# A change to a kernel

A Trainium2 kernel in Tile. Each change is traced through the code before it is run; then its result is given, and at the end why.

## The kernel

This version passes the check below. Parts that the changes do not touch are left out, as marked.

~~~python
from contextlib import ExitStack
from itertools import count
import numpy as np
import concourse.bass as bass
import concourse.tile as tile
from concourse import mybir
from concourse._compat import with_exitstack
F32 = mybir.dt.float32
U32 = mybir.dt.uint32
AF = mybir.ActivationFunctionType
ALU = mybir.AluOpType
PSUM = bass.MemoryType.PSUM
DRAM = bass.MemoryType.DRAM
C = 64
HID = 192
PATCH = 8
MODES = 16
GROUPS = 32
EPS = 1e-5
def _patch_dft():
    p = PATCH
    h, w = np.meshgrid(np.arange(p), np.arange(p), indexing="ij")
    rows, pick = [], []
    for kw in range(p // 2 + 1):
        edge = kw in (0, p // 2)
        for kh in range(p // 2 + 1 if edge else p):
            ang = 2 * np.pi * (kh * h + kw * w) / p
            sel = np.zeros((p, p // 2 + 1))
            sel[kh, kw] += 0.5 if edge else 1.0
            if edge:
                sel[(-kh) % p, kw] += 0.5
            rows.append(np.cos(ang).ravel())
            pick.append(sel.ravel())
            if not (edge and kh in (0, p // 2)):
                rows.append(np.sin(ang).ravel())
                pick.append(sel.ravel())
    fwd = np.array(rows)
    inv = np.linalg.inv(fwd)
    pick = np.array(pick)
    twice = lambda m: np.concatenate([m, m], 0)
    return twice(fwd.T), twice(inv.T), twice(pick).T
def _fno_dft(H, W):
# ... lines 43 to 58 left out
def _constants(H, W):
    f_blk, b_blk, pick = _patch_dft()
    eh, ew, ei, iw = _fno_dft(H, W)
    grp = (np.arange(128) % C) // (C // GROUPS)
    avg = (grp[:, None] == grp[None, :]) / np.sum(grp == 0)
    half = np.arange(128) // C
    ones = half[:, None] == half[None, :]
    g32 = (np.arange(128) % 32) // (C // GROUPS)
    avg32 = (g32[:, None] == g32[None, :]) / np.sum(g32 == 0)
    chan = np.arange(128) % C
    sel32 = np.stack([np.arange(128)[:, None] + 32 * k == chan[None, :] for k in range(2)], 1)
    sel32[32:] = False
    out = {
        "c_ident": np.eye(128), "c_avg32": avg32, "c_sel32": sel32, "c_fdft": f_blk, "c_bdft": b_blk, "c_pick": pick, "c_avg": avg,
        "c_ones": ones, "c_eh": eh, "c_ew": ew, "c_ei": ei, "c_iw": iw,
    }
# ... lines 75 to 92 left out
    return {k: np.ascontiguousarray(v) for k, v in out.items()}
class _Net:
    def __init__(self, ctx, tc, a):
        self.tc, self.nc, self.a = tc, tc.nc, a
        self.B, _, self.H, self.W = a["x"].shape
        nc = self.nc
        cp = self.cp = ctx.enter_context(tc.tile_pool(name="const", bufs=1))
        self.sp = ctx.enter_context(tc.tile_pool(name="stat", bufs=2))
        dp = ctx.enter_context(tc.tile_pool(name="scratch", bufs=1, space=DRAM))
        self.xs = [
            [dp.tile([C, self.H, self.W], F32, tag=f"x{n}_{b}", name=f"x{n}_{b}") for b in range(self.B)]
            for n in (1, 2, 3)
        ]
        self.ident = self.load("c_ident")
        self.avg = self.load("c_avg")
        self.mhalf = cp.tile([128, 1], F32, name="mhalf")
        nc.vector.memset(self.mhalf, -0.5)
        self.r = [cp.tile([128, self.B], F32, name=f"r{n}") for n in range(4)]
        self.nb = [cp.tile([128, self.B], F32, name=f"nb{n}") for n in range(4)]
    def load(self, name, pool=None):
        src = self.a[name]
        t = (pool or self.cp).tile(list(src.shape), F32, name=f"sb_{name}")
        self.nc.sync.dma_start(t, src)
        return t
    def after(self, dma, ins):
        why = mybir.DependencyInfo(mybir.DependencyClass.Sync, mybir.DependencyReason.DATA)
        self.tc.add_manual_dep(dma.ins, ins.ins.name, why, reason="pace")
    def stats_tile(self, name, n):
        return self.sp.tile([128, n, 6], F32, tag=name.split("_")[0], name=name)
    def group_norm(self, n, b, bst, psum):
        nc, sp = self.nc, self.sp
        mv = sp.tile([128, 2], F32, tag="mv", name=f"mv{n}_{b}")
        nc.vector.bn_aggr(mv, bst.rearrange("p n s -> p (n s)"))
        ps = psum(f"gn{n}_{b}")
        nc.tensor.matmul(ps[:, 0:1], self.avg, mv[:, 0:1], start=True, stop=True)
        gm = sp.tile([128, 1], F32, tag="gm", name=f"gm{n}_{b}")
        nc.vector.tensor_copy(gm, ps[:, 0:1])
        d = sp.tile([128, 1], F32, tag="gd", name=f"gd{n}_{b}")
        nc.vector.tensor_sub(d, mv[:, 0:1], gm)
        q = sp.tile([128, 1], F32, tag="gq", name=f"gq{n}_{b}")
        nc.vector.scalar_tensor_tensor(q, d, d, mv[:, 1:2], ALU.mult, ALU.add)
        ps2 = psum(f"gv{n}_{b}")
        nc.tensor.matmul(ps2[:, 0:1], self.avg, q, start=True, stop=True)
        v = sp.tile([128, 1], F32, tag="gv", name=f"gvs{n}_{b}")
        nc.vector.tensor_scalar(v, ps2[:, 0:1], EPS, None, ALU.add)
        r, nb = self.r[n][:, b : b + 1], self.nb[n][:, b : b + 1]
        nc.gpsimd.tensor_tensor(r, v, self.mhalf, ALU.pow)
        nc.vector.scalar_tensor_tensor(nb, gm, -1.0, r, ALU.mult, ALU.mult)
    def group_norm32(self, n, b, bst, avg, sel, psum):
        nc, sp = self.nc, self.sp
        mv = sp.tile([128, 2, 2], F32, tag="mv2", name=f"mv{n}_{b}")
        for k in range(2):
            nc.vector.bn_aggr(mv[:, k, :], bst[:, k].rearrange("p n s -> p (n s)"))
        ps = psum(f"gn{n}_{b}")
        nc.tensor.matmul(ps[:, 0:2], avg, mv[:, :, 0], start=True, stop=True)
        rn = sp.tile([128, 2, 2], F32, tag="rn2", name=f"rn{n}_{b}")
        gm = sp.tile([128, 2], F32, tag="gm2", name=f"gm{n}_{b}")
        nc.vector.tensor_copy(gm, ps[:, 0:2])
        d = sp.tile([128, 2], F32, tag="gd2", name=f"gd{n}_{b}")
        nc.vector.tensor_sub(d, mv[:, :, 0], gm)
        nc.vector.tensor_mul(d, d, d)
        nc.vector.tensor_add(d, d, mv[:, :, 1])
        ps2 = psum(f"gv{n}_{b}")
        nc.tensor.matmul(ps2[:, 0:2], avg, d, start=True, stop=True)
        v = sp.tile([128, 2], F32, tag="gv2", name=f"gvs{n}_{b}")
        nc.vector.tensor_scalar(v, ps2[:, 0:2], EPS, None, ALU.add)
        for k in range(2):
            nc.gpsimd.tensor_tensor(rn[:, k, 0:1], v[:, k : k + 1], self.mhalf, ALU.pow)
        nc.vector.scalar_tensor_tensor(rn[:, :, 1], gm, -1.0, rn[:, :, 0], ALU.mult, ALU.mult)
        ps3 = psum(f"gr{n}_{b}")
        for k in range(2):
            nc.tensor.matmul(ps3[:, 0:2], sel[:, k, :], rn[:, k, :], start=(k == 0), stop=(k == 1))
        nc.vector.tensor_copy(self.r[n][:, b : b + 1], ps3[:, 0:1])
        nc.vector.tensor_copy(self.nb[n][:, b : b + 1], ps3[:, 1:2])
    def normalize(self, dst, src, n, b, p0=0, p1=128):
        self.nc.scalar.activation(
            dst, src, AF.Identity, bias=self.nb[n][p0:p1, b : b + 1], scale=self.r[n][p0:p1, b : b + 1]
        )
    def layer0(self, dst):
        with ExitStack() as ctx:
            self._layer0(ctx, dst)
    def _layer0(self, ctx, dst):
        tc, nc, a, B, H, W = self.tc, self.nc, self.a, self.B, self.H, self.W
        pool = lambda name, bufs, **k: ctx.enter_context(tc.tile_pool(name=name, bufs=bufs, **k))
        pp = pool("l0p", 1, space=PSUM)
        turn = count()
        def pair(name):
            return pp.tile([128, 2, 512], F32, tag=f"p{next(turn) % 4}", name=name)
        small = lambda name: pair(name)[:, 0, :]
        HW2 = W // 2
        NJ = H // 8
        NS = B * NJ
        Q = 32
        halves = [slice(0, C), slice(C, 128)]
        quarters = [slice(k * Q, (k + 1) * Q) for k in range(4)]
        src_t = a["x"].rearrange("b c (j s r) w -> b c j s r w", r=4, s=2)
        def input_stats(b, k, bst, p_st):
            t = p_st.tile([128, 4, W], F32, tag="st", name=f"st{b}_{k}")
            for s in range(2):
                nc.sync.dma_start(t[halves[s]], src_t[b, :, k, s])
            tf = t.rearrange("p r w -> p (r w)")
            n = 4 * W // 512
            for i in range(n):
                nc.vector.bn_stats(bst[:, k * n + i, :], tf[:, i * 512 : (i + 1) * 512])
        new_bst0 = lambda b: self.stats_tile(f"bst0_{b}", NJ * 4 * W // 512)
        with tc.tile_pool(name="l0i", bufs=12) as p_i:
            bst0 = new_bst0(0)
            for k in range(NJ):
                input_stats(0, k, bst0, p_i)
            self.group_norm(0, 0, bst0, small)
        cp = pool("l0c", 1)
        p_st, p_x, p_r, p_xn = pool("l0st", 1), pool("l0x", 2), pool("l0r", 3), pool("l0xn", 1)
# ... lines 205 to 208 left out
        wdw = self.load("w_dw", cp)
        ps = small("psf")
        nc.tensor.matmul(ps[:, :384], pick, filt, start=True, stop=True)
        flt = cp.tile([128, 1, 384], F32, name="flt")
        nc.vector.tensor_copy(flt[:, 0, :], ps[:, :384])
        win = cp.tile([128, 384], F32, name="win")
        for s in range(2):
            nc.sync.dma_start(win[halves[s]], a["w_in"])
        wout = cp.tile([128, 4, C], F32, name="wout")
        for k in range(4):
            nc.sync.dma_start(wout[quarters[k]], a["w_out"][0:128].rearrange("(g q) o -> q g o", q=Q))
        woutc = cp.tile([128, C], F32, name="woutc")
        for s in range(2):
            nc.sync.dma_start(woutc[halves[s]], a["w_out"][128:HID])
        eye = cp.tile([128, Q], F32, name="eye")
# ... lines 224 to 226 left out
        diag = cp.tile([128, 2, 9, Q], F32, name="diag")
        for t in range(2):
            for k in range(9):
                nc.vector.tensor_scalar(diag[:, t, k, :], eye, wdw[:, t, k : k + 1], None, ALU.mult)
        place = lambda t: divmod(t, NJ)
        exists = lambda t: 0 <= t < NS
        x0, xns, xT, xf, ups, yt, lt, vt, ht, rt, po, bst1, gt = ({} for _ in range(13))
        def load_x(t):
            b, j = place(t)
            x = x0[t] = p_x.tile([128, 8, HW2], F32, tag="x", name=f"x0_{t}")
            for s in range(2):
                nc.sync.dma_start(
                    x[halves[s]], a["x"][b, :, 8 * j : 8 * j + 8, s * HW2 : (s + 1) * HW2]
                )
        def rows_of(t):
            b, j = place(t)
            if j > 0:
                return [(b, 8 * j - 2, 0, 4)]
            parts = [(b - 1, H - 2, 0, 1)] if t > 0 else []
            return parts + ([(b, 0, 1, 4)] if t < NS else [])
        def load_r(t):
            r = rt[t] = p_r.tile([128, 4, 2, HW2], F32, tag="r", name=f"r0_{t}")
            for b, row, lo, hi in rows_of(t):
                for s in range(2):
                    nc.sync.dma_start(
                        r[halves[s], lo:hi].rearrange("p k r w -> p (k r) w"),
                        a["x"][b, :, row : row + 2 * (hi - lo), s * HW2 : (s + 1) * HW2],
                    )
        def normalize_x(t):
            if not exists(t):
                return
            xn = xns[t] = p_xn.tile([128, HW2 // 16, 2, 8, 8], F32, tag="xn", name=f"xn_{t}")
            self.normalize(
                xn.rearrange("p k n r w -> p r (k n) w"),
                x0.pop(t).rearrange("p r (m w) -> p r m w", w=8), 0, place(t)[0],
            )
        def transpose_x(t):
            xn = xns.pop(t)
            ps = pair(f"psT_{t}").rearrange("p z (k m) -> p (z k) m", m=128)
            for k in range(8):
                nc.tensor.transpose(ps[:, k, :], xn[:, k].rearrange("p n r w -> p (n r w)"), self.ident)
            xT[t] = p_T.tile([128, 8, 128], F32, tag="xT", name=f"xT_{t}")
            nc.scalar.copy(xT[t], ps)
        def transform_x(t):
            x = xT.pop(t)
            ps = pair(f"psF_{t}").rearrange("p n (k m) -> p n k m", m=C)
            for k in range(8):
                for n in range(2):
                    for s in range(2):
                        nc.tensor.matmul(
                            ps[halves[s], n, k], x[halves[n], k, halves[s]], fdft[halves[n]], start=True, stop=True
                        )
            xf[t] = p_f.tile([128, 2, 8, C], F32, tag="xf", name=f"xf_{t}")
            nc.scalar.copy(xf[t], ps)
        def expand(t, g, k):
            if k == 0:
                ups[t, g] = p_u.tile([128, 2, 4, 384], F32, tag="up", name=f"up_{t}_{g}")
            ps = pair(f"psu_{t}_{g}_{k}")
            for s in range(2):
                for n in range(2):
                    nc.tensor.matmul(
                        ps[halves[n], s, 0:384], xf[t][halves[s], n, 4 * g + k], win[halves[s]], start=True, stop=True
                    )
            nc.vector.tensor_mul(ups[t, g][:, :, k, :], ps[:, :, 0:384], flt.broadcast_to([128, 2, 384]))
        def new_y(t):
            ys = yt[t] = []
            for i in range(3):
                y = p_y.tile([128, 11, W + 2], F32, tag=f"y{i}", name=f"y{i}_{t}")
                nc.gpsimd.memset(y[:, :, 0 : W + 2 : W + 1], 0.0)
                if place(t)[1] == 0:
                    nc.gpsimd.memset(y[:, 0:3, 1 : W + 1], 0.0)
                ys.append(y)
        def copy_y(t):
            if place(t)[1] > 0:
                for y, z in zip(yt[t], yt[t - 1]):
                    nc.scalar.copy(y[:, 0:3, 1 : W + 1], z[:, 8:11, 1 : W + 1])
        def last_y(t):
            ls = lt[t] = []
            for i in range(3):
                y = p_l.tile([128, 4, W + 2], F32, tag=f"l{i}", name=f"l{i}_{t}")
                nc.gpsimd.memset(y[:, :, 0 : W + 2 : W + 1], 0.0)
                nc.gpsimd.memset(y[:, 3, 1 : W + 1], 0.0)
                nc.scalar.copy(y[:, 0:3, 1 : W + 1], yt[t - 1][i][:, 8:11, 1 : W + 1])
                ls.append(y)
        def invert(t, g, i):
            up = ups[t, g]
            ps = pair(f"psy_{t}_{g}_{i}").rearrange("p n (s r k w) -> p n s r k w", s=2, r=8, k=4)
            for s in range(2):
                for k in range(4):
                    for n in range(2):
                        for c in range(2):
                            nc.tensor.matmul(
                                ps[halves[c], n, s, :, k, :],
                                up[halves[n], s, k, i * 128 + c * C : i * 128 + (c + 1) * C],
                                bdft[halves[n]], start=True, stop=True,
                            )
            for s in range(2):
                w0 = 1 + s * HW2 + g * 64
                nc.scalar.copy(
                    yt[t][i][:, 3:11, w0 : w0 + 64].rearrange("p r (k n w) -> p n r k w", k=4, n=2), ps[:, :, s]
                )
        def chunks_of(t):
            return range(1) if t == NS else range(4)
        def rows_in(t, i, p, j, dy):
            y, r = (lt[t][i], dy) if j == 0 and t in lt else (yt[t][i], 2 * j + dy)
            return y[p, r : r + 2]
        def depthwise(t, i):
            d = [pair(f"psd_{t}_{i}_{m}").rearrange("p z (r w) -> p z r w", r=2) for m in range(2)]
            for k in range(9):
                dy, dx = divmod(k, 3)
                for q in range(4):
                    for j in chunks_of(t):
                        nc.tensor.matmul(
                            d[q // 2][quarters[j], q % 2], diag[quarters[q], i, k, :],
                            rows_in(t, i, quarters[q], j, dy)[:, :, dx : dx + W],
                            start=(k == 0), stop=(k == 8), tile_position=(q * Q, j * Q),
                        )
            return d
        def gate_part(t, d):
            p = slice(0, Q * len(chunks_of(t)))
            h = ht[t] = p_h.tile([128, 4, 2, W], F32, tag="h", name=f"h_{t}")
            for m in range(2):
                nc.scalar.activation(h[p, 2 * m : 2 * m + 2], d[m][p], AF.Gelu)
        def value_part(t, d):
            p = slice(0, Q * len(chunks_of(t)))
            for m in range(2):
                hm = ht[t][p, 2 * m : 2 * m + 2]
                nc.vector.tensor_mul(hm, hm, d[m][p])
        def spans_of(t):
            if t not in lt:
                return [(0, 8, yt[t][2], 0)]
            return [(0, 2, lt[t][2], 0)] + ([(2, 8, yt[t][2], 2)] if t < NS else [])
        def vector_tap(t, k):
            dy, dx = divmod(k, 3)
            if k == 0:
                vt[t] = p_v.tile([128, 8, W], F32, tag="v", name=f"v_{t}")
            for lo, hi, y, r in spans_of(t):
                v, s = vt[t][:, lo:hi], y[:, r + dy : r + dy + hi - lo, dx : dx + W]
                if k == 0:
                    nc.scalar.mul(v, s, wdw[:, 2, 0:1])
                else:
                    nc.vector.scalar_tensor_tensor(v, s, wdw[:, 2, k : k + 1], v, ALU.mult, ALU.add)
        def vector_gelu(t, m):
            rows = 2 if t == NS else 8
            if t not in vt or 4 * m >= rows:
                return
            r = slice(4 * m, min(4 * m + 4, rows))
            g = gt[m] = p_g.tile([128, 4, W], F32, tag="g", name=f"g_{t}_{m}")[:, 0 : r.stop - r.start]
            nc.scalar.activation(g[halves[1]], vt[t][halves[0], r], AF.Gelu)
        def vector_gate(t, m):
            if m in gt:
                g = gt.pop(m)
                r = slice(4 * m, 4 * m + g.shape[1])
                nc.vector.tensor_mul(vt[t][halves[m], r], g[halves[1]], vt[t][halves[1], r])
        def project_vector(t):
            po[t] = [pair(f"pso_{t}_{m}") for m in range(1 if t == NS else 2)]
            v = vt.pop(t)
            for z in range(2):
                for m in range(2):
                    j = 2 * m + z
                    if j not in chunks_of(t):
                        continue
                    for s in range(2):
                        nc.tensor.matmul(
                            po[t][m][halves[s], z, 0:W].rearrange("p (r w) -> p r w", r=2), woutc[halves[m]],
                            v[halves[m], 2 * j : 2 * j + 2, s * HW2 : (s + 1) * HW2],
                            start=True, stop=False, tile_position=(m * C, s * C),
                        )
        def project_tensor(t):
            h = ht.pop(t)
            for g in range(4):
                for j in chunks_of(t):
                    for s in range(2):
                        nc.tensor.matmul(
                            po[t][j // 2][halves[s], j % 2, 0:W].rearrange("p (r w) -> p r w", r=2),
                            wout[quarters[j], g, :], h[quarters[j], g, :, s * HW2 : (s + 1) * HW2],
                            start=False, stop=(g == 3), tile_position=(j * Q, s * C),
                        )
        def add_residual(t):
            ps, r = po.pop(t), rt[t]
            for b, row, lo, hi in rows_of(t):
                for m in range(2):
                    k = slice(max(lo, 2 * m), min(hi, 2 * m + 2))
                    if k.start < k.stop:
                        z = slice(k.start - 2 * m, k.stop - 2 * m)
                        rk = r[:, k].rearrange("p k r w -> p k (r w)")
                        nc.vector.tensor_add(rk, rk, ps[m][:, z, 0:W])
        def finish(t):
            r = rt.pop(t)
            for b, row, lo, hi in rows_of(t):
                if b not in bst1:
                    bst1[b] = self.stats_tile(f"bst1_{b}", H // 2)
                for k in range(lo, hi):
                    nc.vector.bn_stats(bst1[b][:, row // 2 + k - lo, :], r[:, k].rearrange("p r w -> p (r w)"))
                for s in range(2):
                    nc.gpsimd.dma_start(
                        dst[b][:, row : row + 2 * (hi - lo), s * HW2 : (s + 1) * HW2],
                        r[halves[s], lo:hi].rearrange("p k r w -> p (k r) w"),
                    )
                if row + 2 * (hi - lo) == H:
                    self.group_norm(1, b, bst1.pop(b), small)
        def vector_taps(t, *ks):
            if t in vt or (ks[0] == 0 and 0 <= t <= NS):
                for k in ks:
                    vector_tap(t, k)
        def next_stats(t, more=False):
            b, j = place(t)
            if b + 1 >= B:
                return
            if j == 0 and not more:
                bst0s[b + 1] = new_bst0(b + 1)
            n = NJ - 3
            if more:
                k = n + j // 8 if j % 8 == 4 and j < 24 else NJ
            else:
                k = j if j < n else NJ
            if k < NJ:
                input_stats(b + 1, k, bst0s[b + 1], p_st)
            if j == n and not more:
                self.group_norm(0, b + 1, bst0s.pop(b + 1), small)
        bst0s = {}
        ordered = tc.manual_schedule(
            engines={mybir.EngineType.PE, mybir.EngineType.DVE, mybir.EngineType.Activation}
        )
        with ordered:
            for t in range(3):
                load_x(t)
            for t in range(2):
                normalize_x(t)
                transpose_x(t)
                transform_x(t)
            for k in range(4):
                expand(0, 0, k)
            new_y(0)
            for k in range(4):
                expand(0, 1, k)
                if k < 3:
                    invert(0, 0, k)
            for k in range(4):
                expand(1, 0, k)
                if k < 3:
                    invert(0, 1, k)
            vector_taps(0, 0)
            for t in range(NS + 2):
                if exists(t + 3):
                    load_x(t + 3)
                if t <= NS:
                    load_r(t)
                if exists(t + 1):
                    new_y(t + 1)
                vector_gelu(t - 1, 0)
                normalize_x(t + 2)
                vector_taps(t, 1)
                vector_gate(t - 1, 0)
                vector_gelu(t - 1, 1)
                vector_taps(t, 2)
                vector_gate(t - 1, 1)
                vector_taps(t, 3, 4)
                if t <= NS:
                    gate_part(t, depthwise(t, 0))
                if t - 1 in vt:
                    project_vector(t - 1)
                    project_tensor(t - 1)
                    add_residual(t - 1)
                if exists(t + 2):
                    transpose_x(t + 2)
                if exists(t + 1):
                    expand(t + 1, 1, 0)
                    invert(t + 1, 0, 0)
                if t - 1 in rt:
                    finish(t - 1)
                next_stats(t, more=True)
                if exists(t + 2):
                    transform_x(t + 2)
                for k in range(1, 4):
                    if exists(t + 1):
                        expand(t + 1, 1, k)
                        if k < 3:
                            invert(t + 1, 0, k)
                if exists(t + 1):
                    copy_y(t + 1)
                vector_taps(t, 5, 6, 7)
                if t <= NS:
                    d = depthwise(t, 1)
                    vector_taps(t, 8)
                    value_part(t, d)
                for k, i in enumerate((2, 0, 1, None)):
                    if i is not None and exists(t + 1):
                        invert(t + 1, 1, i)
                    if exists(t + 2):
                        expand(t + 2, 0, k)
                next_stats(t)
                if t + 1 == NS or place(t + 1)[1] == 0:
                    last_y(t + 1)
                vector_taps(t + 1, 0)
                ups.pop((t + 1, 0), None)
                ups.pop((t + 1, 1), None)
                yt.pop(t - 1, None)
                lt.pop(t - 1, None)
    def layer1(self, src, dst):
        with ExitStack() as ctx:
            self._layer1(ctx, src, dst)
    def _layer1(self, ctx, src, dst):
        tc, nc, a, B, H, W = self.tc, self.nc, self.a, self.B, self.H, self.W
        pool = lambda name, bufs, **k: ctx.enter_context(tc.tile_pool(name=name, bufs=bufs, **k))
        cp, p_x, p_n, p_r = pool("l1c", 1), pool("l1x", 3), pool("l1n", 2), pool("l1r", 3)
        ps_o, ps_s = pool("l1po", 6, space=PSUM), pool("l1ps", 1, space=PSUM)
        small = lambda name: ps_s.tile([128, 512], F32, tag="s", name=name)
        W1 = W + 1
        wk = cp.tile([128, 9, C], F32, name="wk")
        for s in range(2):
            nc.sync.dma_start(wk[s * C : (s + 1) * C], a["k3"].rearrange("c y x o -> c (y x) o"))
        its = [(b, r0) for b in range(B) for r0 in range(0, H, 16)]
        halves = [slice(0, C), slice(C, 128)]
        tiles = [(s, j) for s in range(2) for j in range(2)]
        raws = {}
        def load(n):
            b, r0 = its[n]
            x = p_x.tile([128, 10, W], F32, tag="x", name=f"x1_{n}")
            for s in range(2):
                top = r0 + 8 * s - 1
                i0, i1 = max(0, -top), min(10, H - top)
                nc.sync.dma_start(x[halves[s], i0:i1], src[b][:, top + i0 : top + i1, :])
            xr = p_r.tile([128, 2, 4, W], F32, tag="xr", name=f"xr1_{n}")
            v = src[b][:, r0 : r0 + 16, :].rearrange("c (s j r) w -> j c s r w", s=2, j=2)
            for j in range(2):
                nc.sync.dma_start(xr[halves[j]], v[j])
            raws[n] = x, xr
        load(0)
        for n, (b, r0) in enumerate(its):
            if n + 1 < len(its):
                load(n + 1)
            x, xr = raws.pop(n)
            xn = p_n.tile([128, 10, W + 2], F32, tag="xn", name=f"xn1_{n}")
            nc.gpsimd.memset(xn[:, :, 0 : W + 2 : W + 1], 0.0)
            i0, i1 = 0, 10
            if r0 == 0:
                i0 = 1
                nc.gpsimd.memset(xn[0:C, 0, 1:W1], 0.0)
                self.normalize(xn[C:128, 0, 1:W1], x[C:128, 0], 1, b, C, 128)
                bst = self.stats_tile(f"bst2_{b}", H * W // 1024)
            if r0 + 16 == H:
                i1 = 9
# ... lines 570 to 572 left out
            for i in range(0, 4, 2):
                ps = [ps_o.tile([128, 2, W], F32, tag="o", name=f"ps1_{n}_{i}_{s}") for s in range(2)]
# ... lines 575 to 582 left out
                for s in range(2):
                    xo = xr[:, s, i : i + 2]
                    nc.vector.tensor_add(xo, xo, ps[s])
                    nc.vector.bn_stats(bst[:, r0 // 4 + i + s, :], xo.rearrange("p r w -> p (r w)"))
            v = dst[b][:, r0 : r0 + 16, :].rearrange("c (s j r) w -> j c s r w", s=2, j=2)
            for j in range(2):
                nc.gpsimd.dma_start(v[j], xr[halves[j]])
            if r0 + 16 == H:
                self.group_norm(2, b, bst, small)
    def layer2(self, src, dst):
        with ExitStack() as ctx:
            self._layer2(ctx, src, dst)
    def _layer2(self, ctx, src, dst):
        tc, nc, a, B, H, W = self.tc, self.nc, self.a, self.B, self.H, self.W
        pool = lambda name, bufs, **k: ctx.enter_context(tc.tile_pool(name=name, bufs=bufs, **k))
# ... lines 598 to 601 left out
        def pair(name):
            return pp.tile([128, 2, 512], F32, tag=f"p{next(turn) % 4}", name=name)
        rows2 = lambda t: t.rearrange("p z (r w) -> p z r w", r=2)
        Q = 32
        W1 = W + 1
        ones = cp.tile([128, Q], F32, name="ones")
        nc.vector.memset(ones, 1.0)
        peri, thr, scl = self.load("peri", cp), self.load("thr", cp), self.load("scl", cp)
        avg32, sel32 = self.load("c_avg32", cp), self.load("c_sel32", cp)
        nthr = cp.tile([128, 1], F32, name="nthr")
        nc.vector.tensor_scalar(nthr, thr, -1.0, None, ALU.mult)
        halves = [slice(0, C), slice(C, 128)]
        quarters = [slice(k * Q, (k + 1) * Q) for k in range(4)]
        wc = cp.tile([128, C], F32, name="wc")
        for s in range(2):
            nc.sync.dma_start(wc[halves[s]], a["core"])
        eye = cp.tile([128, Q], F32, name="eye2")
# ... lines 619 to 621 left out
        wp = cp.tile([128, 8, Q], F32, name="wp")
# ... lines 623 to 625 left out
        xns = [p_n.tile([128, 10, W + 2], F32, name=f"xn2_{k}") for k in range(3)]
        z = p_z.tile([128, 2, 10, W + 2], F32, name="z")
# ... lines 628 to 630 left out
        NI = len(its)
        xt, xn, rt, q, masks, sels, po, bst = ({} for _ in range(8))
        def load(n, g, s, ins=None):
            if n >= NI:
                return
            b, r0 = its[n]
            if s == 0:
                xt[n, g] = p_x.tile([128, 10, W], F32, tag="x", name=f"x2_{n}_{g}")
            top = r0 + 16 * g + 8 * s - 1
            i0, i1 = max(0, -top), min(10, H - top)
            d = nc.sync.dma_start(xt[n, g][halves[s], i0:i1], src[b][:, top + i0 : top + i1, :])
            if ins:
                self.after(d, ins)
        def outer(t, n, h, j):
            b, r0 = its[n]
            v = t[b].rearrange("(q p) (g x) w -> p g q (x w)", q=2, g=H // 16)
            g0, x0 = r0 // 16, (8 * h + 2 * j) * W
            return v[:, g0 : g0 + 2, :, x0 : x0 + 2 * W]
        def load_r(n, h, g, ins=None):
            if n >= NI:
                return
            if g == 0:
                rt[n, h] = p_r.tile([128, 2, 2, 2 * W], F32, tag="r", name=f"r2_{n}_{h}")
            for j in range(4):
                d = nc.sync.dma_start(rt[n, h][quarters[j], g], outer(src, n, h, j)[:, g])
                if ins:
                    self.after(d, ins)
        def normalize(n, g):
            if n >= NI:
                return
            b, r0 = its[n]
            x = xt.pop((n, g))
            t = xn[n, g] = xns[(2 * n + g) % 3]
            i0, i1 = 0, 10
            if r0 == 0 and g == 0:
                i0 = 1
                nc.gpsimd.memset(t[0:C, 0, 1:W1], 0.0)
                self.normalize(t[C:128, 0, 1:W1], x[C:128, 0], 2, b, C, 128)
            if r0 + 32 == H and g == 1:
                i1 = 9
                nc.gpsimd.memset(t[C:128, 9, 1:W1], 0.0)
                self.normalize(t[0:C, 9, 1:W1], x[0:C, 9], 2, b, 0, C)
            self.normalize(t[:, i0:i1, 1:W1], x[:, i0:i1], 2, b)
        def differ(n, g, k):
            if n >= NI:
                return
            t = xn[n, g]
            rows, cols, p0, p1 = (
                (8, W1, t[:, 1:9, 1 : W + 2], t[:, 1:9, 0:W1]),
                (9, W, t[:, 1:10, 1:W1], t[:, 0:9, 1:W1]),
                (9, W1, t[:, 1:10, 1 : W + 2], t[:, 0:9, 0:W1]),
                (9, W1, t[:, 1:10, 0:W1], t[:, 0:9, 1 : W + 2]),
            )[k]
            d = p_q.tile([128, 9, W1], F32, tag="q", name=f"q_{n}_{g}_{k}")
            d = q[n, g, k] = d[:, 0:rows, 0:cols]
            nc.vector.tensor_sub(d, p0, p1)
            nc.scalar.activation(d, d, AF.Square)
        parts = ((0, 0, 1), (0, 0, 0), (1, 1, 0), (1, 0, 0), (2, 1, 1), (2, 0, 0), (3, 1, 0), (3, 0, 1))
        def divergence(n, g, loads={}):
            if n >= NI:
                return
            ps = rows2(pair(f"div_{n}_{g}"))
            for m, (k, r, o) in enumerate(parts):
                for h in range(2):
                    for j in range(4):
                        ins = nc.tensor.matmul(
                            ps[quarters[j], h], ones[halves[h]],
                            q[n, g, k][halves[h], r + 2 * j : r + 2 * j + 2, o : o + W],
                            start=(m == 0), stop=(m == 7), tile_position=(h * C, j * Q),
                        )
                for f, args in loads.get(m, ()):
                    f(*args, ins)
            for k in range(4):
                del q[n, g, k]
            po["d", n, g] = ps
        def compare(n, g, *steps):
            if n >= NI:
                return
            if "d" in steps:
                d = q["d", n, g] = p_d.tile([128, 2, 2 * W], F32, tag="d", name=f"d_{n}_{g}")
                nc.scalar.activation(rows2(d), po.pop(("d", n, g)), AF.Identity, bias=nthr)
            if "m" in steps:
                d = q.pop(("d", n, g))
                m = masks[n, g] = p_m.tile([128, 2, 2 * W], F32, tag=f"m{g}", name=f"m_{n}_{g}")
                nc.vector.tensor_scalar(m, d, scl, 0.0, ALU.mult, ALU.is_gt)
        def convolve(n):
            if n >= NI:
                return
            for k in range(5):
                ps = rows2(pair(f"psz_{n}_{k}"))
                for h in range(2):
                    for g in range(2):
                        nc.tensor.matmul(
                            ps[halves[g], h], wc[halves[h]], xn[n, g][halves[h], 2 * k : 2 * k + 2, 1:W1],
                            start=True, stop=True, tile_position=(h * C, g * C),
                        )
                nc.scalar.copy(z[:, :, 2 * k : 2 * k + 2, 1:W1], ps)
        def tap(ps, w, n, h, dy, dx, **flags):
            for g in range(2):
                for k in range(2):
                    i = 2 * g + k
                    for j in range(4):
                        ins = nc.tensor.matmul(
                            rows2(ps[g])[quarters[j], k], w[quarters[i]],
                            z[quarters[i], h, 2 * j + dy : 2 * j + dy + 2, dx : dx + W],
                            tile_position=(i * Q, j * Q), **flags,
                        )
            return ins
        def centre(n, h):
            ps = [pair(f"zero_{n}_{h}_{g}") for g in range(2)]
            tap(ps, eye, n, h, 1, 1, start=True, stop=True)
            for g in range(2):
                t = sels[n, h, g] = p_s.tile([128, 2, 2 * W], F32, tag="s", name=f"sel_{n}_{h}_{g}")
                nc.scalar.copy(t, ps[g])
        def periphery(n, h, loads={}):
            ps = po["o", n, h] = [pair(f"one_{n}_{h}_{g}") for g in range(2)]
            for k, (dy, dx) in enumerate(taps):
                ins = tap(ps, wp[:, k], n, h, dy, dx, start=(k == 0), stop=(k == 7))
                for f, args in loads.get(k, ()):
                    f(*args, ins)
        def select(n, h):
            ps = po.pop(("o", n, h))
            for g in range(2):
                m = masks[n, g][:, h : h + 1].broadcast_to([128, 2, 2 * W])
                nc.vector.copy_predicated(sels[n, h, g], m.bitcast(U32), ps[g])
        def add_residual(n, h):
            for g in range(2):
                r = rt[n, h][:, g]
                nc.vector.tensor_add(r, r, sels.pop((n, h, g)))
            for j in range(4):
                for g in range(2):
                    nc.gpsimd.dma_start(outer(dst, n, h, j)[:, g], rt[n, h][quarters[j], g])
        def statistics(n, h, *gs):
            b, r0 = its[n]
            if b not in bst:
                bst[b] = p_b.tile([128, 2, H // 8, 6], F32, tag="bst", name=f"bst3_{b}")
            r = rt[n, h]
            for g in gs:
                for k in range(2):
                    nc.vector.bn_stats(bst[b][:, k, r0 // 8 + 2 * g + h, :], r[:, g, k])
            if r0 + 32 == H and h == 1 and 1 in gs:
                self.group_norm32(3, b, bst.pop(b), avg32, sel32, lambda name: pair(name)[:, 0, :])
        with tc.manual_schedule(
            engines={
                mybir.EngineType.PE, mybir.EngineType.DVE, mybir.EngineType.Activation, mybir.EngineType.SP
            }
        ):
            for g in range(2):
                for s in range(2):
                    load(0, g, s)
            for s in range(2):
                load(1, 0, s)
            for g in range(2):
                normalize(0, g)
            convolve(0)
            for g in range(2):
                for k in range(4):
                    differ(0, g, k)
                divergence(0, g)
                compare(0, g, "d", "m")
            for s in range(2):
                load(1, 1, s)
            for g in range(2):
                load_r(0, 0, g)
                normalize(1, g)
            for n in range(NI):
                centre(n, 0)
                periphery(n, 0, {1: [(load, (n + 2, 0, 0))], 4: [(load, (n + 2, 0, 1))]})
                for k in range(4):
                    differ(n + 1, 0, k)
                select(n, 0)
                divergence(n + 1, 0, {0: [(load, (n + 2, 1, 0))], 4: [(load, (n + 2, 1, 1))]})
                compare(n + 1, 0, "d")
                differ(n + 1, 1, 0)
                add_residual(n, 0)
                centre(n, 1)
                periphery(n, 1, {0: [(load_r, (n, 1, 0))], 3: [(load_r, (n, 1, 1))]})
                compare(n + 1, 0, "m")
                for k in range(1, 3):
                    differ(n + 1, 1, k)
                statistics(n, 0, 0)
                select(n, 1)
                convolve(n + 1)
                differ(n + 1, 1, 3)
                divergence(n + 1, 1, {1: [(load_r, (n + 1, 0, 0))], 5: [(load_r, (n + 1, 0, 1))]})
                add_residual(n, 1)
                normalize(n + 2, 0)
                compare(n + 1, 1, "d")
                normalize(n + 2, 1)
                statistics(n, 0, 1)
                statistics(n, 1, 0, 1)
                compare(n + 1, 1, "m")
                for h in range(2):
                    rt.pop((n, h))
                for g in range(2):
                    masks.pop((n, g), None)
                    xn.pop((n, g), None)
    def layer3(self, src, dst):
        with ExitStack() as ctx:
            self._layer3(ctx, src, dst)
    def _layer3(self, ctx, src, dst):
        tc, nc, a, B, H, W = self.tc, self.nc, self.a, self.B, self.H, self.W
        pool = lambda c, name, bufs, **k: c.enter_context(tc.tile_pool(name=name, bufs=bufs, **k))
        M = MODES
        NH, NW = H // 128, W // 128
        CC, NK = 8, 4
        cp = pool(ctx, "l3c", 1)
        eh = self.load("c_eh", cp)
        ew = cp.tile([128, NW, 2, 2 * M], F32, name="ew")
        nc.sync.dma_start(ew, a["c_ew"].rearrange("n p r f -> p n r f"))
        ei, iw = self.load("c_ei", cp), self.load("c_iw", cp)
        xm = cp.tile([128, M, M, 3, B], F32, name="xm")
        om = cp.tile([128, M, B, 3, M], F32, name="om")
        halves = [slice(0, C), slice(C, 128)]
        def load(p_x, b, c0, name):
            x = p_x.tile([128, CC, NH, W], F32, tag="x", name=name)
            nc.sync.dma_start(
                x.rearrange("p c n w -> p c (n w)"),
                src[b][c0 : c0 + CC].rearrange("c (p n) w -> p c (n w)", n=NH),
            )
            return x
        with ExitStack() as c2:
            p_x, p_w = pool(c2, "l3x", 3), pool(c2, "l3w", 2)
            p_ah, p_a = pool(c2, "l3ah", 1), pool(c2, "l3a", 3)
            ps_a, ps_t = pool(c2, "l3pa", 2, space=PSUM), pool(c2, "l3pt", 2, space=PSUM)
            ps_x, ps_m = pool(c2, "l3px", 1, space=PSUM), pool(c2, "l3pm", 1, space=PSUM)
            wts = {}
            def load_w(k0):
                wt = wts[k0] = p_w.tile([128, C, NK * M * 2], F32, tag="w", name=f"wt_{k0}")
                for s, w in enumerate(("wf1", "wf2")):
                    nc.sync.dma_start(
                        wt[halves[s]], a[w][:, :, k0 : k0 + NK].rearrange("i o x y r -> i o (x y r)")
                    )
            for b in range(B):
                ah = p_ah.tile([128, NW, C, 4 * M], F32, tag="ah", name=f"ah_{b}")
                for c0 in range(0, C, CC):
                    x = load(p_x, b, c0, f"x3_{b}_{c0}")
                    for c1 in range(0, CC, 4):
                        ps = ps_a.tile([128, 2, W], F32, tag="a", name=f"psa_{b}_{c0}_{c1}")
# ... lines 870 to 875 left out
                        m = p_a.tile([128, 2, W], F32, tag="m", name=f"a_{b}_{c0}_{c1}")
                        nc.scalar.copy(m, ps)
                        pt = ps_t.tile([128, NW, 2, 2, 4 * M], F32, tag="t", name=f"psat_{b}_{c0}_{c1}")
# ... lines 879 to 891 left out
                psx = ps_x.tile([128, 4, 128], F32, tag="x", name=f"psx_{b}")
                ahv = ah.rearrange("p n c (s g k r) -> p n g r k s c", s=2, g=4, k=4)
                for n in range(NW):
                    for ri in range(2):
                        for g in range(4):
                            nc.tensor.matmul(
                                psx[32 * g : 32 * g + 32].rearrange("p k (s c) -> p k s c", s=2),
                                ew[:, n, ri, :], ahv[:, n, g, ri],
                                start=(n == 0 and ri == 0), stop=(n == NW - 1 and ri == 1),
                                tile_position=(0, 32 * g),
                            )
                xw = p_a.tile([128, 4, 128], F32, tag="m", name=f"xw_{b}")
                nc.scalar.copy(xw, psx)
                pxt = ps_x.tile([128, 4, 4, 2, M], F32, tag="xt", name=f"psxt_{b}")
# ... lines 906 to 915 left out
            for k0 in range(0, M, NK):
                if k0 + 2 * NK < M + NK and k0 + NK not in wts:
                    load_w(k0 + NK)
                wt = wts[k0]
                ps = [
                    ps_m.tile([128, NK // 2, M, 2, B], F32, tag=f"m{s}", name=f"psm_{k0}_{s}") for s in range(2)
# ... lines 922 to 941 left out
        with ExitStack() as c2:
# ... lines 943 to 945 left out
            for b in range(B):
                tm = p_tm.tile([2 * M, 128, 2, M], F32, tag="t", name=f"tm_{b}")
                for ri in range(2):
                    for k0 in range(0, M, 4):
                        ps = ps_t.tile([2 * M, 4, 128], F32, tag="t", name=f"pst_{b}_{ri}_{k0}")
# ... lines 951 to 955 left out
                for c0 in range(0, C, CC):
                    x = load(p_x, b, c0, f"x4_{b}_{c0}")
                    for o0 in range(c0, c0 + CC, 4):
                        psz = ps_z.tile([128, H], F32, tag="z", name=f"psz_{b}_{o0}")
# ... lines 960 to 964 left out
                        z = p_z.tile([128, NH, 128], F32, tag="z", name=f"z_{b}_{o0}")
                        nc.scalar.copy(z.rearrange("p n h -> p h n"), psz.rearrange("p (h n) -> p h n", n=NH))
                        for o in range(4):
                            q = slice(32 * o, 32 * o + 32)
                            psy = ps_y.tile([128, NH, W], F32, tag="y", name=f"psy3_{b}_{o0}_{o}")
# ... lines 970 to 981 left out
def kernel_body(ctx: ExitStack, tc: tile.TileContext, a, out):
    net = _Net(ctx, tc, a)
    x1, x2, x3 = net.xs
    net.layer0(x1)
    net.layer1(x1, x2)
    net.layer2(x2, x3)
    net.layer3(x3, out)
def kernel(**inputs):
    import concourse.bacc as bacc
    from concourse.bass_utils import run_bass_kernel_spmd
    B, _, H, W = inputs["x"].shape
# ... lines 993 to 995 left out
    for name, v in data.items():
        arrays[f"in_{name}_dram"] = v
        aps[name] = nc.dram_tensor(f"in_{name}_dram", v.shape, mybir.dt.from_np(v.dtype), kind="ExternalInput").ap()
    out = nc.dram_tensor("out_0_dram", (B, C, H, W), F32, kind="ExternalOutput").ap()
# ... lines 1000 to 1004 left out
~~~

## The check

Each version is built for the chip and then run in the instruction-level simulator with its race detector on. The run must end, and the outputs must be finite and agree with the reference within bounds. A version can fail by a data race, a semaphore race, a deadlock, NaN or inf, wrong values, a read of memory that it has not written, or a refusal by the build. The simulator fills memory that was never written with NaN and refuses most reads of bytes that still belong to an earlier tile. Tile gives a tile its slot at its first write; tiles of one tag take their slots in the order in which the code first writes them, while other ready work may be reordered; a deadlock over slots is found when the kernel is built. The race detector takes semaphore waits and drains, with what follows from them, as order. Queue order serves between TensorE's matmuls and transposes, except in the row-tile case below; on another engine it does not order a compute instruction's write after an earlier compute instruction's read, whatever the distance. It also counts as data races, when nothing orders them, two engines on one PSUM bank and 32-partition quadrant, reads included; two matmuls from different row tiles of one tiling mode into one bank and quadrant; and two Pool instructions in which different Q7 cores both read or both write the same 16 partitions, the cores being counted from each operand's start partition. A wait on an engine's compute instruction covers its earlier compute instructions. Most reads of SBUF or PSUM bytes last written under another tensor's name are refused, padding included.

## Change 1, to the kernel above

~~~diff
--- before.py
+++ after.py
@@ -119,32 +119,41 @@
         self.tc.add_manual_dep(dma.ins, ins.ins.name, why, reason="pace")
     def stats_tile(self, name, n):
         return self.sp.tile([128, n, 6], F32, tag=name.split("_")[0], name=name)
-    def group_norm(self, n, b, bst, psum):
+    def group_norm(self, *args):
+        for _ in self.group_norm_parts(*args):
+            pass
+    def group_norm_parts(self, n, b, bst, psum):
         nc, sp = self.nc, self.sp
         mv = sp.tile([128, 2], F32, tag="mv", name=f"mv{n}_{b}")
         nc.vector.bn_aggr(mv, bst.rearrange("p n s -> p (n s)"))
+        yield
         ps = psum(f"gn{n}_{b}")
         nc.tensor.matmul(ps[:, 0:1], self.avg, mv[:, 0:1], start=True, stop=True)
+        yield
         gm = sp.tile([128, 1], F32, tag="gm", name=f"gm{n}_{b}")
         nc.vector.tensor_copy(gm, ps[:, 0:1])
         d = sp.tile([128, 1], F32, tag="gd", name=f"gd{n}_{b}")
         nc.vector.tensor_sub(d, mv[:, 0:1], gm)
         q = sp.tile([128, 1], F32, tag="gq", name=f"gq{n}_{b}")
         nc.vector.scalar_tensor_tensor(q, d, d, mv[:, 1:2], ALU.mult, ALU.add)
+        yield
         ps2 = psum(f"gv{n}_{b}")
         nc.tensor.matmul(ps2[:, 0:1], self.avg, q, start=True, stop=True)
+        yield
         v = sp.tile([128, 1], F32, tag="gv", name=f"gvs{n}_{b}")
         nc.vector.tensor_scalar(v, ps2[:, 0:1], EPS, None, ALU.add)
         r, nb = self.r[n][:, b : b + 1], self.nb[n][:, b : b + 1]
         nc.gpsimd.tensor_tensor(r, v, self.mhalf, ALU.pow)
         nc.vector.scalar_tensor_tensor(nb, gm, -1.0, r, ALU.mult, ALU.mult)
-    def group_norm32(self, n, b, bst, avg, sel, psum):
+    def group_norm32_parts(self, n, b, bst, avg, sel, psum):
         nc, sp = self.nc, self.sp
         mv = sp.tile([128, 2, 2], F32, tag="mv2", name=f"mv{n}_{b}")
         for k in range(2):
             nc.vector.bn_aggr(mv[:, k, :], bst[:, k].rearrange("p n s -> p (n s)"))
+        yield
         ps = psum(f"gn{n}_{b}")
         nc.tensor.matmul(ps[:, 0:2], avg, mv[:, :, 0], start=True, stop=True)
+        yield
         rn = sp.tile([128, 2, 2], F32, tag="rn2", name=f"rn{n}_{b}")
         gm = sp.tile([128, 2], F32, tag="gm2", name=f"gm{n}_{b}")
         nc.vector.tensor_copy(gm, ps[:, 0:2])
@@ -152,16 +161,20 @@
         nc.vector.tensor_sub(d, mv[:, :, 0], gm)
         nc.vector.tensor_mul(d, d, d)
         nc.vector.tensor_add(d, d, mv[:, :, 1])
+        yield
         ps2 = psum(f"gv{n}_{b}")
         nc.tensor.matmul(ps2[:, 0:2], avg, d, start=True, stop=True)
+        yield
         v = sp.tile([128, 2], F32, tag="gv2", name=f"gvs{n}_{b}")
         nc.vector.tensor_scalar(v, ps2[:, 0:2], EPS, None, ALU.add)
         for k in range(2):
             nc.gpsimd.tensor_tensor(rn[:, k, 0:1], v[:, k : k + 1], self.mhalf, ALU.pow)
         nc.vector.scalar_tensor_tensor(rn[:, :, 1], gm, -1.0, rn[:, :, 0], ALU.mult, ALU.mult)
+        yield
         ps3 = psum(f"gr{n}_{b}")
         for k in range(2):
             nc.tensor.matmul(ps3[:, 0:2], sel[:, k, :], rn[:, k, :], start=(k == 0), stop=(k == 1))
+        yield
         nc.vector.tensor_copy(self.r[n][:, b : b + 1], ps3[:, 0:1])
         nc.vector.tensor_copy(self.nb[n][:, b : b + 1], ps3[:, 1:2])
     def normalize(self, dst, src, n, b, p0=0, p1=128):
@@ -424,7 +437,7 @@
                         r[halves[s], lo:hi].rearrange("p k r w -> p (k r) w"),
                     )
                 if row + 2 * (hi - lo) == H:
-                    self.group_norm(1, b, bst1.pop(b), small)
+                    norms.append(self.group_norm_parts(1, b, bst1.pop(b), small))
         def vector_taps(t, *ks):
             if t in vt or (ks[0] == 0 and 0 <= t <= NS):
                 for k in ks:
@@ -435,16 +448,20 @@
                 return
             if j == 0 and not more:
                 bst0s[b + 1] = new_bst0(b + 1)
-            n = NJ - 3
+            n = NJ - 4
             if more:
-                k = n + j // 8 if j % 8 == 4 and j < 24 else NJ
+                k = n + j // 6 if j % 6 == 4 and j < 24 else NJ
             else:
                 k = j if j < n else NJ
             if k < NJ:
                 input_stats(b + 1, k, bst0s[b + 1], p_st)
-            if j == n and not more:
-                self.group_norm(0, b + 1, bst0s.pop(b + 1), small)
-        bst0s = {}
+            if j == n - 1 and not more:
+                norms.append(self.group_norm_parts(0, b + 1, bst0s.pop(b + 1), small))
+        def next_norms():
+            for parts in list(norms):
+                if next(parts, self) is self:
+                    norms.remove(parts)
+        bst0s, norms = {}, []
         ordered = tc.manual_schedule(
             engines={mybir.EngineType.PE, mybir.EngineType.DVE, mybir.EngineType.Activation}
         )
@@ -484,6 +501,7 @@
                 vector_taps(t, 3, 4)
                 if t <= NS:
                     gate_part(t, depthwise(t, 0))
+                next_norms()
                 if t - 1 in vt:
                     project_vector(t - 1)
                     project_tensor(t - 1)
@@ -503,6 +521,7 @@
                         expand(t + 1, 1, k)
                         if k < 3:
                             invert(t + 1, 0, k)
+                next_norms()
                 if exists(t + 1):
                     copy_y(t + 1)
                 vector_taps(t, 5, 6, 7)
@@ -510,6 +529,7 @@
                     d = depthwise(t, 1)
                     vector_taps(t, 8)
                     value_part(t, d)
+                next_norms()
                 for k, i in enumerate((2, 0, 1, None)):
                     if i is not None and exists(t + 1):
                         invert(t + 1, 1, i)
@@ -519,10 +539,13 @@
                 if t + 1 == NS or place(t + 1)[1] == 0:
                     last_y(t + 1)
                 vector_taps(t + 1, 0)
+                next_norms()
                 ups.pop((t + 1, 0), None)
                 ups.pop((t + 1, 1), None)
                 yt.pop(t - 1, None)
                 lt.pop(t - 1, None)
+            while norms:
+                next_norms()
     def layer1(self, src, dst):
         with ExitStack() as ctx:
             self._layer1(ctx, src, dst)
@@ -769,7 +792,14 @@
                 for k in range(2):
                     nc.vector.bn_stats(bst[b][:, k, r0 // 8 + 2 * g + h, :], r[:, g, k])
             if r0 + 32 == H and h == 1 and 1 in gs:
-                self.group_norm32(3, b, bst.pop(b), avg32, sel32, lambda name: pair(name)[:, 0, :])
+                norms.append(
+                    self.group_norm32_parts(3, b, bst.pop(b), avg32, sel32, lambda name: pair(name)[:, 0, :])
+                )
+        def next_norms():
+            for parts in list(norms):
+                if next(parts, self) is self:
+                    norms.remove(parts)
+        norms = []
         with tc.manual_schedule(
             engines={
                 mybir.EngineType.PE, mybir.EngineType.DVE, mybir.EngineType.Activation, mybir.EngineType.SP
@@ -799,10 +829,12 @@
                 for k in range(4):
                     differ(n + 1, 0, k)
                 select(n, 0)
+                next_norms()
                 divergence(n + 1, 0, {0: [(load, (n + 2, 1, 0))], 4: [(load, (n + 2, 1, 1))]})
                 compare(n + 1, 0, "d")
                 differ(n + 1, 1, 0)
                 add_residual(n, 0)
+                next_norms()
                 centre(n, 1)
                 periphery(n, 1, {0: [(load_r, (n, 1, 0))], 3: [(load_r, (n, 1, 1))]})
                 compare(n + 1, 0, "m")
@@ -810,6 +842,7 @@
                     differ(n + 1, 1, k)
                 statistics(n, 0, 0)
                 select(n, 1)
+                next_norms()
                 convolve(n + 1)
                 differ(n + 1, 1, 3)
                 divergence(n + 1, 1, {1: [(load_r, (n + 1, 0, 0))], 5: [(load_r, (n + 1, 0, 1))]})
@@ -825,6 +858,8 @@
                 for g in range(2):
                     masks.pop((n, g), None)
                     xn.pop((n, g), None)
+            while norms:
+                next_norms()
     def layer3(self, src, dst):
         with ExitStack() as ctx:
             self._layer3(ctx, src, dst)
~~~

### Trace

1. Hunks in order.
   - `group_norm` becomes a driver that exhausts `group_norm_parts`. The parts yield after `bn_aggr`, after the first matmul, after q, and after the second matmul. Tags are unchanged.
   - `group_norm32` becomes `group_norm32_parts`, with six yields.
   - `finish` appends a generator to `norms` instead of running the norm.
   - `next_stats`: n goes from NJ-3 to NJ-4, the `more` stride from 8 to 6, and the norm is appended at j == n-1.
   - `next_norms` and `norms` are new in layer 0. It is called four times per trip, with a drain loop at the end.
   - In layer 2, `statistics` appends. There are three `next_norms` calls per trip and a drain loop.

   The PSUM touched is the `pair` ring: tags p0 to p3, each [128, 2, 512] fp32, so two banks each. bufs is 1 in layer 0; layer 2's pool line is left out.

2. Does the driver still run the whole norm? `for _ in self.group_norm_parts(*args): pass` resumes to exhaustion, and the statements keep their old order. The initial `self.group_norm(0, 0, bst0, small)` and layer 1's call are therefore unchanged. `next(parts, self) is self` is true only on exhaustion, since each yield gives None. `list(norms)` is a copy, so removal during the loop is safe.

3. Do the statistics cover every row block? Two rows of W fill a 512-column bank, so W = 256. H is not printed as a number; take NJ = 32 for the hand run. Then n = 28. Plain calls do k = j for j = 0..27. `more` calls hit j = 4, 10, 16, 22, giving j // 6 = 0, 1, 2, 3 and k = 28, 29, 30, 31. All 32 blocks are written once. The former code had n = 29 with j = 4, 12, 20 giving 29 to 31, so the counts agree. The last write (k = 27, at j = 27) precedes the append, which precedes the first resume.

4. Is r/nb for image b+1 written before it is read? The generator is appended at j = 27 before the fourth call. That call runs `bn_aggr`. At j = 28 the four calls run the gn matmul, the gm/d/q part, the gv matmul, and the final part. The first reader is `normalize_x(t + 2)` at j = 30. The write comes first in code order, so no stale read follows.

5. Do the deferred `bst` tiles outlive their slots? `stats_tile` takes bufs = 2 per tag. bst1 of image b-1 is still read while bst1 of image b begins, which makes two tiles live. The third is first written an image later, well after the deferred read. The mv, gm, gd, gq and gv tags also have two slots, and the two kinds of norm are appended at different j (27 against 1). This place holds.

6. Does a PSUM tile now stay open across a yield? In the parts:
   `ps = psum(f"gn{n}_{b}")`, then `nc.tensor.matmul(ps[:, 0:1], ...)`, then `yield`, then `nc.vector.tensor_copy(gm, ps[:, 0:1])`.
   The write and the read fall in two different `next_norms` calls. `psum` is `small`, which is `pair(name)[:, 0, :]`, so gn takes a turn in the ring that the convolution pairs use. Formerly the copy followed the matmul directly.

7. How many turns pass in between? Take t = 28 with more than one image, and call gn's turn T, so its tag is p(T mod 4). The first call of the trip writes gn, after `gate_part`. Before the second call, the code opens:
   - `project_vector(27)`: two pairs, T+1 and T+2 (vt[27] exists);
   - `transpose_x(30)`: T+3;
   - `expand(29, 1, 0)`: T+4, the same tag as gn.

   The pool is `pool("l0p", 1, space=PSUM)`, one slot per tag. The first expand matmul therefore needs the slot that gn holds, and gn is released only after all its accessors, the copy into gm included.

8. Can DVE reach that copy? PE, DVE and Activation are all listed in `tc.manual_schedule`, so DVE keeps code order. Before the copy DVE has `add_residual(27)`, which can run, since po was written earlier at T+1 and T+2. Then comes `expand(29, 1, 0)`'s own `nc.vector.tensor_mul(ups[t, g][:, :, k, :], ps[:, :, 0:384], ...)`, which reads the T+4 tile. That tile's matmuls on PE wait for gn's slot. The slot waits for the copy into gm, and the copy stands behind the `tensor_mul`. The cycle closes: PE expand matmul, gn release, DVE copy, DVE `tensor_mul`, PE expand matmul.

9. Could something open it? Moving the copy ahead would break the DVE order the schedule fixes, and moving gn after expand would break both the PE order and the tag order. There is no second slot. The existing pairs avoid this because their readers come before the ring wraps: `add_residual` directly follows projection, and `gate_part` directly follows `depthwise`. The gv part repeats the fault: its matmul is at call 3 and its reader at call 4, with four inverts and expands or more between them.

10. Does this depend on B? With one image, `next_stats` returns at `b + 1 >= B`. Norm 1 then arises only at t = NS+1, where calls 3 and 4 have no pairs between them, so it would drain. B is not printed as a number, but the kernel loops over images and prefetches statistics for b+1, so at least two images are likely.

11. Layer 2, briefly. A norm appended at the end of trip n runs `bn_aggr` after `select(n+1, 0)` and its matmul after `add_residual`. Then `centre` takes T+1 and T+2, and `periphery` T+3 and T+4. If that pool also has one slot, the periphery tile at T+4 waits for gn's copy, which DVE holds behind `select(n+1, 1)`, a reader of that periphery tile. The shape is the same for every image but the last.

12. Other faults: each part keeps its engine and operands, so no new illegal operand appears, and no r or nb value is read early. The slot cycle of steps 7 and 8 is fixed by code order rather than by timing, and it is met when the schedule is built, ahead of any numeric result. The forecast is a deadlock over the PSUM ring, with the unprinted batch size as the main doubt.

Verdict before the run: it deadlocks (chance of passing: 6 in 100).

### Result

The version deadlocked.

~~~text
DeadlockException: Deadlock detected!
Tile l0_64_45007 (needed by I-45008, InstMemset from kernel.py::320) is waiting for a slot of tag 'l0' of pool 'l0l' (bufs=1); all of that tag's slots are held by l0_32_22835.
Tile l1_64_45011 (needed by I-45012, InstMemset from kernel.py::320) is waiting for a slot of tag 'l1' of pool 'l0l' (bufs=1); all of that tag's slots are held by l1_32_22839.
Tile l2_64_45015 (needed by I-45016, InstMemset from kernel.py::320) is waiting for a slot of tag 'l2' of pool 'l0l' (bufs=1); all of that tag's slots are held by l2_32_22843.
Tile r0_30_21468 (needed by I-21469, InstDMACopy from kernel.py::264) is waiting for a slot of tag 'r' of pool 'l0r' (bufs=3); all of that tag's slots are held by r0_27_19389, r0_28_20082, r0_29_20782.
Tile y0_30_20785 (needed by I-20786, InstMemset from kernel.py::308) is waiting for a slot of tag 'y0' of pool 'l0y' (bufs=2); all of that tag's slots are held by y0_28_19392, y0_29_20085.
Tile y2_30_20789 (needed by I-20790, InstMemset from kernel.py::308) is waiting for a slot of tag 'y2' of pool 'l0y' (bufs=2); all of that tag's slots are held by y2_28_19396, y2_29_20089.
Tile y1_30_20787 (needed by I-20788, InstMemset from kernel.py::308) is waiting for a slot of tag 'y1' of pool 'l0y' (bufs=2); all of that tag's slots are held by y1_28_19394, y1_29_20087.
Tile x0_33_21465 (needed by I-21466, InstDMACopy from kernel.py::251) is waiting for a slot of tag 'x' of pool 'l0x' (bufs=2); all of that tag's slots are held by x0_31_20079, x0_32_20779.
Tile st2_1_24244 (needed by I-24245, InstDMACopy from kernel.py::205) is waiting for a slot of tag 'st' of pool 'l0st' (bufs=1); all of that tag's slots are held by st2_0_23545.
Tile psu_29_1_0_20310 (needed by I-20311, InstMatmult from kernel.py::300) is waiting for a slot of tag 'p1' of pool 'l0p' (bufs=1); all of that tag's slots are held by gn0_1_20252.
[cut]
~~~

## Trying a fix

Steps 7 and 8 found it: `psu_29_1_0` waits for tag `p1`, pool `l0p`, bufs=1, held by `gn0_1`. Steps 9 and 11 name the `gv` and layer 2 siblings. Each PSUM result must be read in its matmul's part, so five yields go. The message is cut.

~~~diff
--- before.py
+++ after.py
@@ -130,5 +130,4 @@
         ps = psum(f"gn{n}_{b}")
         nc.tensor.matmul(ps[:, 0:1], self.avg, mv[:, 0:1], start=True, stop=True)
-        yield
         gm = sp.tile([128, 1], F32, tag="gm", name=f"gm{n}_{b}")
         nc.vector.tensor_copy(gm, ps[:, 0:1])
@@ -140,5 +139,4 @@
         ps2 = psum(f"gv{n}_{b}")
         nc.tensor.matmul(ps2[:, 0:1], self.avg, q, start=True, stop=True)
-        yield
         v = sp.tile([128, 1], F32, tag="gv", name=f"gvs{n}_{b}")
         nc.vector.tensor_scalar(v, ps2[:, 0:1], EPS, None, ALU.add)
@@ -154,5 +152,4 @@
         ps = psum(f"gn{n}_{b}")
         nc.tensor.matmul(ps[:, 0:2], avg, mv[:, :, 0], start=True, stop=True)
-        yield
         rn = sp.tile([128, 2, 2], F32, tag="rn2", name=f"rn{n}_{b}")
         gm = sp.tile([128, 2], F32, tag="gm2", name=f"gm{n}_{b}")
@@ -165,5 +162,4 @@
         ps2 = psum(f"gv{n}_{b}")
         nc.tensor.matmul(ps2[:, 0:2], avg, d, start=True, stop=True)
-        yield
         v = sp.tile([128, 2], F32, tag="gv2", name=f"gvs{n}_{b}")
         nc.vector.tensor_scalar(v, ps2[:, 0:2], EPS, None, ALU.add)
@@ -175,5 +171,4 @@
         for k in range(2):
             nc.tensor.matmul(ps3[:, 0:2], sel[:, k, :], rn[:, k, :], start=(k == 0), stop=(k == 1))
-        yield
         nc.vector.tensor_copy(self.r[n][:, b : b + 1], ps3[:, 0:1])
         nc.vector.tensor_copy(self.nb[n][:, b : b + 1], ps3[:, 1:2])
~~~

No norm tile crosses a yield, and at every `next_norms` call the readers of earlier pairs already stand in the code, so each ring slot waits only for earlier work. `r` and `nb` come at the second call of j = 28, before `normalize_x` at j = 30. Layer 2's `bn_aggr` precedes the next image's `bst3`. The number of turns stays the same. What remains is a fault hidden in left-out pools or in the new statistics spacing; that seems unlikely. Chance of passing: 92 in 100.

The patched version passed the check.

The run confirms that no slot cycle, race or wrong value is left for the check; the patched version was not run on a chip. The patch cures the fault for the check. It gives up work placed between a norm's matmul and its PSUM reader; the other yields stay. "No norm tile crosses a yield" is true of PSUM tiles only: `mv` and `q`, in SBUF, still do. The `gv` and layer 2 hunks were not tested alone. "Each PSUM result must be read in its matmul's part" is stricter than the ring needs: in layer 2, with the other four yields gone, only `divergence` takes a turn between the call that would write `gr` and the call that would read it, so that yield closes no cycle by itself.

## Why change 1 failed

The rule is the pool's: a tile keeps its slot until all its accessors are done, and with one slot per tag the fourth turn after it needs that slot. `manual_schedule` adds that PE and DVE keep code order, so a reader placed behind work on the newer tile is never reached. Before the change, each norm's PSUM reader directly followed its matmul, ahead of any further turn.

On a chip. The build stops while the instructions are being ordered, so no program exists and nothing reaches a chip.

The trace in hindsight. Steps 7 and 8 decided it and hold. The trial value of 32 for NJ in step 3 is supported by `l0_32` and `l0_64`, and the batch doubt of step 10 is settled by `st2_0`, which belongs to a third image. Step 9's "four inverts and expands or more" holds: the count is seven, three inverts and four expands. That second cycle was not run by itself. Step 11 rests on a left-out pool line, as it says, and its cycle was not run either. The patched version removes the yields at both places too.

To carry over. When a helper that takes a tile from a rotating ring is split by yields, count the turns taken between the write and its last reader. If they reach the turn that needs the same slot again, check whether that reader stands, in a fixed engine order, behind work that waits for the newer tile.
